# A change to a kernel

A Trainium2 kernel in raw Bass. Each change is traced through the code before it is run; then its result is given, and at the end why.

## The inputs

The reference program's inputs, by name, type and shape:

~~~text
dense_ctx: float32 [512, 16]
ids: int32 [512, 39]
tbl_0: float32 [1000, 16]
tbl_1: float32 [12500, 16]
tbl_2: float32 [1000, 16]
tbl_3: float32 [12500, 16]
tbl_4: float32 [12500, 16]
tbl_5: float32 [12500, 16]
tbl_6: float32 [125000, 16]
tbl_7: float32 [1250, 16]
tbl_8: float32 [125000, 16]
tbl_9: float32 [12500, 16]
tbl_10: float32 [1250, 16]
tbl_11: float32 [12500, 16]
tbl_12: float32 [125000, 16]
tbl_13: float32 [12500, 16]
tbl_14: float32 [1000, 16]
tbl_15: float32 [125000, 16]
tbl_16: float32 [125000, 16]
tbl_17: float32 [1000, 16]
tbl_18: float32 [1250, 16]
tbl_19: float32 [1250, 16]
tbl_20: float32 [125000, 16]
tbl_21: float32 [1000, 16]
tbl_22: float32 [125000, 16]
tbl_23: float32 [12500, 16]
tbl_24: float32 [125000, 16]
tbl_25: float32 [12500, 16]
tbl_26: float32 [1250, 16]
tbl_27: float32 [12500, 16]
tbl_28: float32 [12500, 16]
tbl_29: float32 [1000, 16]
tbl_30: float32 [1000, 16]
tbl_31: float32 [12500, 16]
tbl_32: float32 [125000, 16]
tbl_33: float32 [1000, 16]
tbl_34: float32 [1000, 16]
tbl_35: float32 [12500, 16]
tbl_36: float32 [1250, 16]
tbl_37: float32 [12500, 16]
tbl_38: float32 [125000, 16]
W_top1: float32 [272, 512]
b_top1: float32 [512]
W_top2: float32 [512, 256]
b_top2: float32 [256]
W_top3: float32 [256, 1]
L0_rec_W0: float32 [1521, 128]
L0_rec_W1: float32 [4992, 128]
~~~

## The kernel

This version passes the check below.

~~~python
from contextlib import ExitStack
import concourse.bass as bass
from concourse import mybir
F32 = mybir.dt.float32
F32R = mybir.dt.float32r
BF16 = mybir.dt.bfloat16
I32 = mybir.dt.int32
ALU = mybir.AluOpType
ACT = mybir.ActivationFunctionType
P = 128
B, NF, D, O = 512, 39, 16, 128
CTX, H1, H2 = 16, 512, 256
TILE = 128
TILES = B // TILE
PAIRS = NF * (NF + 1) // 2
KT = -(-PAIRS // P)
REM = PAIRS - (KT - 1) * P
LEAP = 32
R = 3 * NF
COLS = 512
GROUPS = TILE * D // COLS
GB = COLS // D
BB = P // D
SUB = GB // BB
MX = NF + 1
SELS = KT + 1
GS = TILES * GROUPS
M1, M2 = H1 // P, H2 // P
STEP = KT
BACK = STEP - 1
ROWS0 = 2 * NF
TURNED = R + BACK
WIN = BACK + NF + 2 * STEP
EARLY = 32
CHUNKS = 4
NR = 9
NL = 2
NE = 2
CH = GS * CHUNKS
SMALL = 1000
LOOK_T = 2
LOOK_S = 8
LOOK_P = SMALL // LOOK_S
PARTS = 3
def tiles_of(i):
    return (0,) if i == 0 else (2 * i - 1, 2 * i)
def right_index(c):
    return c // CHUNKS * (CHUNKS - 1) + max(c % CHUNKS - 1, 0)
def right_chunk(rc):
    return rc // (CHUNKS - 1) * CHUNKS + 1 + rc % (CHUNKS - 1)
def turns_first(q):
    return q % GROUPS == GROUPS - 1 and q < GS - 1
L2_SHARE = 6
def layer2_part(c):
    t, i = c // (GROUPS * CHUNKS) - 1, c % (GROUPS * CHUNKS) - (CHUNKS + 1)
    if t < 0 or t == TILES - 1 or i < 0:
        return None
    m0 = i * L2_SHARE
    return (t, m0, min(m0 + L2_SHARE, NF)) if m0 < NF else None
def mlp_tile(q):
    return q // GROUPS - 1 if q % GROUPS == GROUPS - 1 and q >= GROUPS else None
def turn_entries():
    tile = [[("tile", t, b) for b in range(4)] for t in range(TILES)]
    e = [[("e", q, 0)] for q in range(GS)]
    z = [[("z", q, j) for j in range(SUB)] for q in range(GS)]
    out = tile[0]
    for q in range(GS):
        out = out + (tile[q // GROUPS + 1] if turns_first(q) else []) + (z[q - 1] if q else []) + e[q]
    return out + z[GS - 1]
def field(m):
    return (m - BACK) % NF
def cin_tower(nc, A, out):
    ctx = ExitStack()
    with ctx:
        def sb(name, shape, dt=F32):
            return ctx.enter_context(nc.sbuf_tensor(name, shape, dt))
        def sem(name):
            return ctx.enter_context(nc.semaphore(name))
        def windows(ap, offset, *dims):
            return bass.AP(ap.tensor, ap.offset + offset, [ap.ap[0]] + [list(d) for d in dims])
        look = [f for f in range(NF) if A[f"tbl_{f}"].shape[0] == SMALL]
        NL1 = len(look)
        look_banks = [look[n:n + 4] for n in range(0, NL1, 4)]
        def gathered(t, f0, f1):
            return sum(1 for f in range(f0, f1) if t >= LOOK_T or f not in look)
        ident = sb("ident", [P, P])
        sel = sb("sel", [NF, SELS, P], BF16)
        pick = sb("pick", [NF, WIN], BF16)
        own = sb("own", [P, BB])
        shift = sb("shift", [NF, R])
        onehot = sb("onehot", [P, SELS, WIN], BF16)
        wr = sb("wr", [R, KT, O])
        w1 = sb("w1", [P, NF, O])
        wt1 = sb("wt1", [P, 2, H1])
        wt1_ctx = sb("wt1_ctx", [CTX, H1])
        wt2 = sb("wt2", [P, M1, H2])
        wt3 = sb("wt3", [P, M2])
        b1 = sb("b1", [P, M1])
        b2 = sb("b2", [P, M2])
        ctx_t = sb("ctx_t", [CTX, B])
        ids = sb("ids", [P, TILES, NF], I32)
        emb = sb("emb", [P, NE, NF * D])
        ext = sb("ext", [P, D, TURNED])
        turned_room = [sb(f"turned{p}", [P, GROUPS, COLS]) for p in range(2)]
        turned = [there[0:TURNED, :, :] for there in turned_room]
        left = [sb(f"left{p}", [R, COLS]) for p in range(NL)]
        prod0 = [sb(f"prod0{p}", [ROWS0, COLS]) for p in range(2)]
        right_all = sb("right", [P, NR * 2, COLS])
        right = [right_all[:, 2 * p:2 * p + 2, :] for p in range(NR)]
        x1_sb = [sb(f"x1_sb{p}", [P, SUB, O]) for p in range(2)]
        diag = [sb(f"diag{p}", [P, SUB, BB, MX]) for p in range(2)]
        z_all = sb("z_sb", [P, 2, MX, TILE])
        z_sb = [z_all[:, p] for p in range(2)]
        look_first = sb("look_first", [LOOK_P, 1], I32)
        look_first_f = sb("look_first_f", [LOOK_P, 1])
        ids_f = sb("ids_f", [P, LOOK_T, NF])
        z_room = [z_all[0:LOOK_P, p, :, :].rearrange("p m b -> p (m b)") for p in range(2)]
        look_tbl = z_room[1][:, 0:NL1 * LOOK_S * D].rearrange("p (n s d) -> p n s d", s=LOOK_S, d=D)
        look_ids = [there.rearrange("p (n b) -> p n b", b=TILE) for there in (
            z_room[1][:, NL1 * LOOK_S * D:NL1 * (LOOK_S * D + TILE)],
            turned_room[1][:, :, :].rearrange("p g c -> p (g c)")[0:LOOK_P, 0:NL1 * TILE])]
        look_parts = z_room[1][:, NL1 * (LOOK_S * D + TILE):NL1 * (LOOK_S * D + TILE) + NL1 * LOOK_S * PARTS * D // 2].bitcast(
            BF16).rearrange("p (n s a d) -> p n s a d", s=LOOK_S, a=PARTS, d=D)
        r2_sb = sb("r2_sb", [P, TILE])
        h1_sb = sb("h1_sb", [P, M1, TILE])
        h2_sb = sb("h2_sb", [P, M2, TILE])
        y_sb = sb("y_sb", [1, B])
        from_ctx = sb("from_ctx", [P, M1, B])
        h1_sum = sb("h1_sum", [P, M1, TILE])
        warm = sb("warm", [1, 1])
        spare = right_all[:, :, :].rearrange("p a b -> p (a b)")
        w0 = spare[:, 0:KT * O]
        w0_mirror = spare[:, KT * O:2 * KT * O]
        look_hot = z_room[0][:, 0:LOOK_S * NL1 * TILE // 2].bitcast(BF16).rearrange("p (s n b) -> p s n b", s=LOOK_S, b=TILE)
        w0_parts = sb("w0_parts", [P, KT, 2, O], F32R)
        place_all = sb("place", [P, 3, STEP * R], F32R)
        place = [place_all[:, p, :] for p in range(3)]
        bank = [ctx.enter_context(nc.psum_tensor(f"bank{n}", [P, 512], F32)) for n in range(8)]
        ps_x = bank[0:2]
        ps_turn = bank[2:5]
        ps_mlp = bank[5]
        ps_left = bank[6:8]
        ps_place = [bank[n][0:R, :].rearrange("r (k h o) -> r k h o", k=2, o=O) for n in range(4)]
        ps_look_ids = bank[4:7]
        ps_look = bank[4:6]
        ps_onehot = bank[7]
        ps_last1 = [bank[n][:, 0:TILE] for n in (6, 7, 0, 1)]
        ps_last2 = bank[2:2 + M2]
        ps_last_y = bank[4]
        turn_order = turn_entries()
        def turn_bank(*entry):
            return ps_turn[turn_order.index(entry) % 3]
        def x_bank(q):
            return ps_x[q % 2]
        s_ids = sem("s_ids")
        s_look_tbl = sem("s_look_tbl")
        s_look_first = sem("s_look_first")
        s_ids_f = sem("s_ids_f")
        s_look_ids = sem("s_look_ids")
        s_look_part = sem("s_look_part")
        s_look_rest = sem("s_look_rest")
        s_look_ids_sb = sem("s_look_ids_sb")
        s_look_hot = sem("s_look_hot")
        s_look = sem("s_look")
        s_look_emb = sem("s_look_emb")
        s_sel = sem("s_sel")
        s_ident = sem("s_ident")
        s_w0 = sem("s_w0")
        s_w1 = sem("s_w1")
        s_ctx_in = sem("s_ctx_in")
        s_wt = sem("s_wt")
        s_ps_onehot = sem("s_ps_onehot")
        s_onehot = sem("s_onehot")
        s_w0_sum = sem("s_w0_sum")
        s_w0_hi = sem("s_w0_hi")
        s_w0_lo = sem("s_w0_lo")
        s_twice = sem("s_twice")
        s_place = sem("s_place")
        s_placed = sem("s_placed")
        s_wr_a = sem("s_wr_a")
        s_wr_d = sem("s_wr_d")
        s_own = sem("s_own")
        s_ones = sem("s_ones")
        s_gather_early = [sem(f"s_gather_early{t}") for t in range(TILES)]
        s_gather = [sem(f"s_gather{t}") for t in range(TILES)]
        s_ext = sem("s_ext")
        s_turn = sem("s_turn")
        s_turned_a = sem("s_turned_a")
        s_turned_d = sem("s_turned_d")
        s_left_in = [sem(f"s_left_in{p}") for p in range(NL)]
        s_right_in = [sem(f"s_right_in{p}") for p in range(NR)]
        s_left_ps = sem("s_left_ps")
        s_shift = sem("s_shift")
        s_left_first = sem("s_left_first")
        s_prod = sem("s_prod")
        s_l1 = sem("s_l1")
        s_x1 = sem("s_x1")
        s_m = sem("s_m")
        s_diag = sem("s_diag")
        s_z = sem("s_z")
        s_z_sb = sem("s_z_sb")
        s_r2 = sem("s_r2")
        s_r2_sb = sem("s_r2_sb")
        s_ctx = sem("s_ctx")
        s_from_ctx = sem("s_from_ctx")
        s_h1_sum = sem("s_h1_sum")
        s_h1 = sem("s_h1")
        s_h1_sb = sem("s_h1_sb")
        s_h2 = sem("s_h2")
        s_h2_sb = sem("s_h2_sb")
        s_y = sem("s_y")
        s_y_sb = sem("s_y_sb")
        s_out = sem("s_out")
        block = ctx.enter_context(nc.Block())
        @block.sync
        def _(sp):
            sp.dma_start(ids[:, :, :], A["ids"].rearrange("(t p) f -> p t f", p=P)).then_inc(s_ids, 16)
            sp.dma_start(ident[:, :], A["ident"]).then_inc(s_ident, 16)
            sp.dma_start(sel[:, :, :], A["sel"][0:NF, :, :].bitcast(BF16)).then_inc(s_sel, 16)
            for j0, j1, f0 in ((0, BACK, NF - BACK), (BACK, BACK + NF, 0), (BACK + NF, WIN, 0)):
                sp.dma_start(pick[:, j0:j1], A["sel_m"][0:NF, f0:f0 + j1 - j0].bitcast(BF16)).then_inc(s_sel, 16)
            sp.dma_start(w0, A["w0"].rearrange("p k o -> p (k o)")).then_inc(s_w0, 16)
            sp.dma_start(w0_mirror, A["w0_mirror"].rearrange("p k o -> p (k o)")).then_inc(s_w0, 16)
            for n, f in enumerate(look):
                sp.dma_start(look_tbl[:, n, :, :], A[f"tbl_{f}"].rearrange("(p s) d -> p s d", s=LOOK_S)).then_inc(s_look_tbl, 16)
            sp.dma_start(wt1_ctx[:, :], A["wt1_ctx"]).then_inc(s_ctx_in, 16)
            sp.dma_start(ctx_t[:, :], A["ctx_t"]).then_inc(s_ctx_in, 16)
            sp.dma_start(b1[:, :], A["b1"]).then_inc(s_ctx_in, 16)
            sp.dma_start(w1[:, :, :], A["w1"]).then_inc(s_w1, 16)
            sp.dma_start(wt1[:, :, :], A["wt1"]).then_inc(s_wt, 16)
            sp.dma_start(wt2[:, :, :], A["wt2"]).then_inc(s_wt, 16)
            sp.dma_start(wt3[:, :], A["wt3"]).then_inc(s_wt, 16)
            sp.dma_start(b2[:, :], A["b2"]).then_inc(s_wt, 16)
            def load_left(q):
                t, g = divmod(q, GROUPS)
                if q > NL:
                    sp.wait_ge(s_left_ps, q - NL)
                for i in range(3):
                    sp.dma_start(left[q % NL][i * NF:(i + 1) * NF, :],
                                 turned[t % 2][BACK + STEP * i:BACK + STEP * i + NF, g, :],
                                 ).then_inc(s_left_in[q % NL], 16)
            def load_right(c):
                q, i = divmod(c, CHUNKS)
                t, g = divmod(q, GROUPS)
                rc = right_index(c)
                if rc >= NR:
                    sp.wait_ge(s_l1, right_chunk(rc - NR) + 1)
                for n, k in enumerate(tiles_of(i)):
                    sp.dma_start(right[rc % NR][0:R, n, :], turned[t % 2][k:k + R, g, :]).then_inc(s_right_in[rc % NR], 16)
            for q in range(GS):
                if q % GROUPS == 0:
                    sp.wait_ge(s_turned_a, 2 * (q // GROUPS + 1))
                    sp.wait_ge(s_turned_d, 2 * (q // GROUPS + 1))
                if q > 0:
                    load_left(q)
                for i in range(1, CHUNKS):
                    load_right(q * CHUNKS + i)
            sp.wait_ge(s_y_sb, TILES)
            sp.dma_start(out.rearrange("b o -> o b"), y_sb[:, :]).then_inc(s_out, 16)
            sp.wait_ge(s_out, 16)
        @block.gpsimd
        def _(pool):
            nc.gpsimd.iota(look_first[:, :], pattern=[[0, 1]], base=0, channel_multiplier=LOOK_S).then_inc(s_look_first, 1)
            pool.wait_ge(s_ids, 16)
            for t in range(TILES):
                if t >= NE:
                    pool.wait_ge(s_ext, 3 * (t - NE + 1))
                for f in range(NF):
                    if gathered(t, f, f + 1) == 0:
                        continue
                    nc.gpsimd.indirect_dma_start(
                        out=emb[:, t % NE, f * D:(f + 1) * D], out_offset=None, in_=A[f"tbl_{f}"],
                        in_offset=bass.IndirectOffsetOnAxis(ap=ids[:, t, f:f + 1], axis=0),
                    ).then_inc(s_gather_early[t] if f < EARLY else s_gather[t], 16)
        def take_turned(copy, t, b):
            return copy(turned[t % 2][:, :, :].rearrange("r g (j d b) -> r d (g j) b", d=D, b=BB)[:, b * 4:(b + 1) * 4, :, :],
                        turn_bank("tile", t, b)[0:TURNED, :].rearrange("r (d n b) -> r d n b", d=4, b=BB))
        @block.scalar
        def _(act):
            def extend(t, f0, f1):
                fields = emb[:, t % NE, :].rearrange("p (f d) -> p d f", d=D)
                thrice = ext[:, :, BACK:TURNED].rearrange("p d (i f) -> p i d f", i=3)
                nc.scalar.copy(thrice[:, :, :, f0:f1], fields[:, :, f0:f1].unsqueeze(1).to_broadcast([P, 3, D, f1 - f0]),
                               ).then_inc(s_ext, 1)
            def extend_early(t):
                if t:
                    act.wait_ge(s_turn, 4 * t)
                if t < LOOK_T:
                    act.wait_ge(s_look_emb, (t + 1) * NL1)
                act.wait_ge(s_gather_early[t], 16 * gathered(t, 0, EARLY))
                extend(t, 0, EARLY)
            def extend_late(t):
                act.wait_ge(s_gather[t], 16 * gathered(t, EARLY, NF))
                extend(t, EARLY, NF)
                nc.scalar.copy(ext[:, :, 0:BACK], emb[:, t % NE, :].rearrange("p (f d) -> p d f", d=D)[:, :, NF - BACK:NF],
                               ).then_inc(s_ext, 1)
            def take_turned_a(t):
                for b in (0, 2):
                    act.wait_ge(s_turn, 4 * t + b + 1)
                    take_turned(nc.scalar.copy, t, b).then_inc(s_turned_a, 1)
            def take_left(q):
                act.wait_ge(s_left_in[q % NL], 48 * ((q + 1) // NL))
                if q >= 2:
                    act.wait_ge(s_prod, (q - 1) * CHUNKS)
                nc.scalar.copy(ps_left[q % 2][0:R, :], left[q % NL][0:R, :]).then_inc(s_left_ps, 1)
            def take_x1(q):
                act.wait_ge(s_l1, (q + 1) * CHUNKS)
                nc.scalar.copy(x1_sb[q % 2][:, :, :],
                               x_bank(q)[:, :].rearrange("p (j o) -> p j o", j=SUB)).then_inc(s_x1, 1)
            def take_z(q, j):
                act.wait_ge(s_z, q * SUB + j + 1)
                t, g = divmod(q, GROUPS)
                b0 = g * GB + j * BB
                nc.scalar.copy(z_sb[t % 2][:, :, b0:b0 + BB].rearrange("n m b -> n b m"),
                               turn_bank("z", q, j)[:, 0:BB * MX].rearrange("n (b m) -> n b m", m=MX)).then_inc(s_z_sb, 1)
            def take_r2(t):
                act.wait_ge(s_r2, t + 1)
                nc.scalar.copy(r2_sb[:, :], ps_mlp[:, 0:TILE]).then_inc(s_r2_sb, 1)
            def take_h1(t):
                act.wait_ge(s_h1_sum, t + 1)
                nc.scalar.activation(h1_sb[:, :, :], h1_sum[:, :, :], ACT.Relu).then_inc(s_h1_sb, 1)
            def take_h2(t):
                act.wait_ge(s_h2, t + 1)
                for m in range(M2):
                    last = nc.scalar.activation(h2_sb[:, m, :], ps_mlp[:, m * TILE:(m + 1) * TILE], ACT.Relu,
                                                bias=b2[:, m:m + 1])
                last.then_inc(s_h2_sb, 1)
            def take_y(t):
                act.wait_ge(s_y, t + 1)
                nc.scalar.copy(y_sb[:, t * TILE:(t + 1) * TILE], ps_mlp[0:1, 0:TILE]).then_inc(s_y_sb, 1)
            act.wait_ge(s_ids, 16)
            nc.scalar.copy(warm[:, :], ids[0:1, 0, 0:1])
            for t in range(LOOK_T):
                act.wait_ge(s_look_ids, (t + 1) * NL1)
                for n, fields in enumerate(look_banks):
                    nc.scalar.copy(look_ids[t][:, 4 * n:4 * n + len(fields), :],
                                   ps_look_ids[n][0:LOOK_P, 0:len(fields) * TILE].rearrange("p (n b) -> p n b", b=TILE),
                                   ).then_inc(s_look_ids_sb, 1)
            act.wait_ge(s_look_tbl, 16 * NL1)
            for i in range(PARTS):
                if i:
                    act.wait_ge(s_look_rest, i)
                nc.scalar.copy(look_parts[:, :, :, i, :], look_tbl[:, :, :, :]).then_inc(s_look_part, 1)
            act.wait_ge(s_w0_sum, 1)
            nc.scalar.copy(w0_parts[:, :, 0, :], w0.rearrange("p (k o) -> p k o", o=O)).then_inc(s_w0_hi, 1)
            act.wait_ge(s_ctx_in, 16 * 3)
            for m in range(M1):
                act.wait_ge(s_ctx, m + 1)
                nc.scalar.activation(from_ctx[:, m, :], bank[m][:, :], ACT.Identity,
                                     bias=b1[:, m:m + 1]).then_inc(s_from_ctx, 1)
            act.wait_ge(s_ident, 16)
            for i in range(3):
                there, off = shift[:, i * NF:(i + 1) * NF], BACK + STEP * i
                nc.scalar.copy(there[:, 0:NF - off], ident[0:NF, off:NF])
                nc.scalar.copy(there[:, NF - off:NF], ident[0:NF, 0:off]).then_inc(s_shift, 1)
            extend_early(0)
            act.wait_ge(s_placed, 2 * KT)
            for n, ps in enumerate(ps_place):
                k0, k1 = 2 * n, min(2 * n + 2, KT)
                nc.scalar.copy(wr[:, k0:k1, :], ps[:, 0:k1 - k0, 0, :]).then_inc(s_wr_a, 1)
            extend_late(0)
            take_turned_a(0)
            act.wait_ge(s_wt, 16 * 4)
            for q in range(GS):
                for i in range(CHUNKS):
                    c = q * CHUNKS + i
                    before = layer2_part(c - 1) if c else None
                    if before and before[2] == NF:
                        take_r2(before[0])
                    if i == 0 and turns_first(q):
                        extend_late(q // GROUPS + 1)
                    if q > 0 and i == 0:
                        take_x1(q - 1)
                    if i == 0 and turns_first(q):
                        take_turned_a(q // GROUPS + 1)
                    if q > 0 and mlp_tile(q - 1) is not None and i == 0:
                        take_h2(mlp_tile(q - 1))
                    if i == 1 and q < GS - 1:
                        take_left(q + 1)
                    if q > 0 and 1 <= i < 3:
                        take_z(q - 1, 2 * i - 2)
                        take_z(q - 1, 2 * i - 1)
                    if q > 0 and mlp_tile(q - 1) is not None and i == 2:
                        take_y(mlp_tile(q - 1))
                    if mlp_tile(q) is not None and i == 2:
                        take_h1(mlp_tile(q))
                    if i == CHUNKS - 1 and turns_first(q + 1):
                        extend_early((q + 1) // GROUPS + 1)
            take_x1(GS - 1)
            take_h2(TILES - 2)
            take_y(TILES - 2)
            for j in range(SUB):
                take_z(GS - 1, j)
            take_r2(TILES - 1)
            for m in range(M1):
                act.wait_ge(s_h1, TILES - 1 + m + 1)
                nc.scalar.activation(h1_sb[:, m, :], ps_last1[m], ACT.Relu, bias=b1[:, m:m + 1]).then_inc(s_h1_sb, 1)
            for m in range(M2):
                act.wait_ge(s_h2, TILES - 1 + m + 1)
                nc.scalar.activation(h2_sb[:, m, :], ps_last2[m][:, 0:TILE], ACT.Relu,
                                     bias=b2[:, m:m + 1]).then_inc(s_h2_sb, 1)
            act.wait_ge(s_y, TILES)
            nc.scalar.copy(y_sb[:, B - TILE:B], ps_last_y[0:1, 0:TILE]).then_inc(s_y_sb, 1)
        @block.vector
        def _(dve):
            def take_turned_d(t):
                for b in (1, 3):
                    dve.wait_ge(s_turn, 4 * t + b + 1)
                    take_turned(nc.vector.tensor_copy, t, b).then_inc(s_turned_d, 1)
            def multiply(c):
                if c >= CH:
                    return
                q, i = divmod(c, CHUNKS)
                t, g = divmod(q, GROUPS)
                if i == 0:
                    if q:
                        dve.wait_ge(s_left_ps, q)
                    else:
                        dve.wait_ge(s_left_first, 1)
                    if q >= 2:
                        dve.wait_ge(s_l1, (q - 2) * CHUNKS + 1)
                    nc.vector.tensor_tensor(prod0[q % 2][:, :], turned[t % 2][0:ROWS0, g, :], ps_left[q % 2][0:ROWS0, :],
                                            ALU.mult).then_inc(s_prod, 1)
                    return
                rc = right_index(c)
                dve.wait_ge(s_right_in[rc % NR], 32 * (rc // NR + 1))
                nc.vector.tensor_tensor(right[rc % NR][0:R], right[rc % NR][0:R],
                                        ps_left[q % 2][0:R, :].unsqueeze(1).to_broadcast([R, 2, COLS]),
                                        ALU.mult).then_inc(s_prod, 1)
            def spread(q, j):
                if j == 0:
                    dve.wait_ge(s_m, q + 1)
                if q >= 2:
                    dve.wait_ge(s_z, (q - 2) * SUB + j + 1)
                e_m = turn_bank("e", q, 0)[:, j * NF:(j + 1) * NF].unsqueeze(1)
                nc.vector.tensor_tensor(diag[q % 2][:, j, :, 0:NF], e_m.to_broadcast([P, BB, NF]),
                                        own[:, :].unsqueeze(2).to_broadcast([P, BB, NF]),
                                        ALU.mult).then_inc(s_diag, 1)
            def add_ctx(t):
                dve.wait_ge(s_h1, t + 1)
                nc.vector.tensor_tensor(h1_sum[:, :, :], ps_mlp[:, :].rearrange("p (m b) -> p m b", m=M1),
                                        from_ctx[:, :, t * TILE:(t + 1) * TILE], ALU.add).then_inc(s_h1_sum, 1)
            def meet(k2):
                r = P if k2 < KT - 1 else REM
                for n, (a, b) in enumerate(((0, k2 + 1), (k2 + 1, 0))):
                    e = 2 * k2 + n
                    if e >= 3:
                        dve.wait_ge(s_placed, e - 2)
                    to = place[e % 3][0:r, :]
                    last = nc.vector.tensor_tensor(to.rearrange("p (k i m) -> p k i m", k=STEP, i=3),
                                                   windows(onehot[0:r, a, :], BACK, (0, STEP), (STEP, 3), (1, NF)),
                                                   windows(ps_onehot[0:r, b * WIN:(b + 1) * WIN], 0,
                                                           (1, STEP), (0, 3), (1, NF)), ALU.mult)
                    if n:
                        last.then_inc(s_twice, 1)
                        dve.wait_ge(s_twice, k2 + 1)
                        last = nc.vector.tensor_tensor(to[:, BACK * R:BACK * R + NF], to[:, BACK * R:BACK * R + NF].bitcast(F32),
                                                       to[:, BACK * R:BACK * R + NF].bitcast(F32), ALU.subtract)
                    last.then_inc(s_place, 1)
            def compare(t, n):
                nc.vector.tensor_scalar(look_hot[:, n, :, :], look_ids[t][:, :, :], float(n), look_first_f[:, :],
                                        ALU.subtract, ALU.is_equal).then_inc(s_look_hot, 1)
            def take_look(t):
                dve.wait_ge(s_look, t + 1)
                for n, f in enumerate(look):
                    nc.vector.tensor_reduce(emb[:, t, f * D:(f + 1) * D],
                                            ps_look[t][:, n * PARTS * D:(n + 1) * PARTS * D].rearrange("b (a d) -> b d a", d=D),
                                            mybir.AxisListType.X, ALU.add).then_inc(s_look_emb, 1)
            dve.wait_ge(s_ids, 16)
            nc.vector.tensor_copy(ids_f[:, :, :], ids[:, 0:LOOK_T, :]).then_inc(s_ids_f, 1)
            dve.wait_ge(s_look_first, 1)
            nc.vector.tensor_copy(look_first_f[:, :], look_first[:, :]).then_inc(s_ids_f, 1)
            dve.wait_ge(s_ident, 16)
            nc.vector.tensor_reduce(own[:, :], ident[:, :].rearrange("p (d c) -> p c d", c=BB), mybir.AxisListType.X,
                                    ALU.add).then_inc(s_own, 1)
            dve.wait_ge(s_own, 1)
            for p in range(2):
                nc.vector.tensor_copy(diag[p][:, :, :, NF:MX],
                                      own[:, :].unsqueeze(1).unsqueeze(3).to_broadcast([P, SUB, BB, 1]),
                                      ).then_inc(s_ones, 1)
            dve.wait_ge(s_ps_onehot, 1)
            nc.vector.tensor_copy(onehot[:, :, :], ps_onehot[:, 0:SELS * WIN].rearrange("p (k f) -> p k f", f=WIN),
                                  ).then_inc(s_onehot, 1)
            dve.wait_ge(s_look_ids_sb, len(look_banks))
            dve.wait_ge(s_ids_f, 2)
            for n in range(LOOK_S):
                compare(0, n)
            for i in range(PARTS - 1):
                dve.wait_ge(s_look_part, i + 1)
                if i == 0:
                    dve.wait_ge(s_look_tbl, 16 * NL1)
                nc.vector.tensor_tensor(look_tbl[:, :, :, :], look_tbl[:, :, :, :], look_parts[:, :, :, i, :],
                                        ALU.subtract).then_inc(s_look_rest, 1)
            dve.wait_ge(s_w0, 16 * 2)
            nc.vector.tensor_tensor(w0, w0, w0_mirror, ALU.add).then_inc(s_w0_sum, 1)
            dve.wait_ge(s_onehot, 1)
            meet(0)
            dve.wait_ge(s_w0_hi, 1)
            dve.wait_ge(s_w0_sum, 1)
            nc.vector.tensor_tensor(w0_parts[:, :, 1, :], w0.rearrange("p (k o) -> p k o", o=O),
                                    w0_parts[:, :, 0, :].bitcast(F32), ALU.subtract).then_inc(s_w0_lo, 1)
            for k2 in range(1, KT):
                meet(k2)
                if k2 == 2:
                    take_look(0)
            dve.wait_ge(s_placed, 2 * KT)
            for n, ps in enumerate(ps_place):
                k0, k1 = 2 * n, min(2 * n + 2, KT)
                dve.wait_ge(s_wr_a, n + 1)
                nc.vector.tensor_tensor(wr[:, k0:k1, :], wr[:, k0:k1, :], ps[:, 0:k1 - k0, 1, :], ALU.add).then_inc(s_wr_d, 1)
            dve.wait_ge(s_look_ids_sb, 2 * len(look_banks))
            for n in range(LOOK_S // 2):
                compare(1, n)
            take_turned_d(0)
            dve.wait_ge(s_from_ctx, M1)
            for c in range(3):
                multiply(c)
            for q in range(GS):
                for i in range(CHUNKS):
                    c = q * CHUNKS + i
                    if q > 0 and i == 0:
                        for j in range(SUB):
                            spread(q - 1, j)
                    if i == 0 and turns_first(q):
                        take_turned_d(q // GROUPS + 1)
                    if i == 2 and mlp_tile(q) is not None:
                        add_ctx(mlp_tile(q))
                    multiply(c + 3)
                    if q == 0:
                        compare(1, LOOK_S // 2 + i)
                    if q == 1 and i == 3:
                        take_look(1)
            for j in range(SUB):
                spread(GS - 1, j)
        @block.tensor
        def _(pe):
            def take_turn(*entry):
                e = turn_order.index(entry)
                if e >= 3:
                    kind, n, j = turn_order[e - 3]
                    if kind == "tile":
                        pe.wait_ge(s_turned_d if j % 2 else s_turned_a, 2 * n + j // 2 + 1)
                    elif kind == "e":
                        pe.wait_ge(s_diag, (n + 1) * SUB)
                    else:
                        pe.wait_ge(s_z_sb, n * SUB + j + 1)
                return turn_bank(*entry)
            def turn_tile(t):
                for b in range(4):
                    ps = take_turn("tile", t, b)
                    if b == 0:
                        pe.wait_ge(s_ext, 3 * (t + 1))
                    for d in range(4):
                        last = nc.tensor.transpose(ps[0:TURNED, d * TILE:(d + 1) * TILE], ext[:, b * 4 + d, :], ident[:, :])
                    last.then_inc(s_turn, 1)
            def layer1(c):
                q, i = divmod(c, CHUNKS)
                x = x_bank(q)
                r = R if i else ROWS0
                if i == 0 and q >= 2:
                    pe.wait_ge(s_x1, q - 1)
                pe.wait_ge(s_prod, c + 1)
                for n, k in enumerate(tiles_of(i)):
                    prod = right[right_index(c) % NR][0:r, n, :] if i else prod0[q % 2][:, :]
                    for j in range(SUB):
                        last = nc.tensor.matmul(x[:, j * O:(j + 1) * O], prod[:, j * P:(j + 1) * P], wr[0:r, k, :],
                                                start=(k == 0 and j == 0), stop=(k == KT - 1 and j == SUB - 1))
                last.then_inc(s_l1, 1)
            def turn_e(q):
                t, g = divmod(q, GROUPS)
                ps = take_turn("e", q, 0)
                for j in range(SUB):
                    last = nc.tensor.transpose(ps[:, j * NF:(j + 1) * NF], turned[t % 2][0:NF, g, j * P:(j + 1) * P],
                                               ident[0:NF, 0:NF])
                last.then_inc(s_m, 1)
            def interact(q, j):
                if j == 0:
                    pe.wait_ge(s_x1, q + 1)
                pe.wait_ge(s_diag, q * SUB + j + 1)
                nc.tensor.matmul(take_turn("z", q, j)[:, 0:BB * MX], x1_sb[q % 2][:, j, :],
                                 diag[q % 2][:, j, :, :].rearrange("p b m -> p (b m)"),
                                 start=True, stop=True).then_inc(s_z, 1)
            def layer2(t, m0, m1):
                if m0 == 0:
                    pe.wait_ge(s_z_sb, (t + 1) * (GROUPS * SUB))
                    if t:
                        pe.wait_ge(s_y_sb, t)
                for m in range(m0, m1):
                    last = nc.tensor.matmul(ps_mlp[:, 0:TILE], w1[:, field(m), :], z_sb[t % 2][:, m, :],
                                            start=(m == 0), stop=(m == NF - 1))
                if m1 == NF:
                    last.then_inc(s_r2, 1)
            def hidden1(t):
                pe.wait_ge(s_r2_sb, t + 1)
                for m in range(M1):
                    o, w = ps_mlp[:, m * TILE:(m + 1) * TILE], slice(m * P, (m + 1) * P)
                    nc.tensor.matmul(o, wt1[:, 0, w], z_sb[t % 2][:, NF, :], start=True, stop=False)
                    last = nc.tensor.matmul(o, wt1[:, 1, w], r2_sb[:, :], start=False, stop=True)
                last.then_inc(s_h1, 1)
            def hidden2(t):
                pe.wait_ge(s_h1_sb, t + 1)
                for m in range(M2):
                    for c in range(M1):
                        last = nc.tensor.matmul(ps_mlp[:, m * TILE:(m + 1) * TILE], wt2[:, c, m * P:(m + 1) * P],
                                                h1_sb[:, c, :], start=(c == 0), stop=(c == M1 - 1))
                last.then_inc(s_h2, 1)
            def output(t):
                pe.wait_ge(s_h2_sb, t + 1)
                for c in range(M2):
                    last = nc.tensor.matmul(ps_mlp[0:1, 0:TILE], wt3[:, c:c + 1], h2_sb[:, c, :],
                                            start=(c == 0), stop=(c == M2 - 1))
                last.then_inc(s_y, 1)
            def broadcast_ids(t):
                for n, f in enumerate(look):
                    nc.tensor.matmul(ps_look_ids[n // 4][0:LOOK_P, n % 4 * TILE:(n % 4 + 1) * TILE],
                                     ids_f[:, t, f:f + 1].to_broadcast([P, LOOK_P]), ident[:, :],
                                     start=True, stop=True).then_inc(s_look_ids, 1)
            def look_up(t):
                for i in range(LOOK_S):
                    pe.wait_ge(s_look_hot, t * LOOK_S + i + 1)
                    for n in range(NL1):
                        last = nc.tensor.matmul(ps_look[t][:, n * PARTS * D:(n + 1) * PARTS * D], look_hot[:, i, n, :],
                                                look_parts[:, n, i, :, :].rearrange("p a d -> p (a d)"),
                                                start=(i == 0 and n == 0), stop=(i == LOOK_S - 1 and n == NL1 - 1))
                last.then_inc(s_look, 1)
            pe.wait_ge(s_ident, 16)
            pe.wait_ge(s_ids_f, 2)
            broadcast_ids(0)
            pe.wait_ge(s_sel, 16 * 4)
            for k in range(SELS):
                last = nc.tensor.matmul(ps_onehot[:, k * WIN:(k + 1) * WIN], sel[:, k, :], pick[:, :],
                                        start=True, stop=True)
            last.then_inc(s_ps_onehot, 1)
            pe.wait_ge(s_look_ids_sb, len(look_banks))
            broadcast_ids(1)
            pe.wait_ge(s_ctx_in, 16 * 3)
            for m in range(M1):
                nc.tensor.matmul(bank[m][:, :], wt1_ctx[:, m * P:(m + 1) * P], ctx_t[:, :],
                                 start=True, stop=True).then_inc(s_ctx, 1)
            pe.wait_ge(s_look_ids_sb, 2 * len(look_banks))
            pe.wait_ge(s_look_part, PARTS)
            look_up(0)
            pe.wait_ge(s_from_ctx, M1)
            pe.wait_ge(s_w0_lo, 1)
            for e in range(2 * KT):
                k2 = e // 2
                r = P if k2 < KT - 1 else REM
                pe.wait_ge(s_place, e + 1)
                for k in range(KT):
                    last = nc.tensor.matmul(ps_place[k // 2][:, k % 2].rearrange("r h o -> r (h o)"),
                                            place[e % 3][0:r, k * R:(k + 1) * R],
                                            w0_parts[0:r, k2, :, :].rearrange("p h o -> p (h o)"),
                                            start=(e == 0 and k % 2 == 0),
                                            stop=(e == 2 * KT - 1 and (k % 2 == 1 or k == KT - 1)))
                last.then_inc(s_placed, 1)
            pe.wait_ge(s_ident, 16)
            pe.wait_ge(s_ones, 2)
            pe.wait_ge(s_wr_d, len(ps_place))
            turn_tile(0)
            pe.wait_ge(s_shift, 3)
            pe.wait_ge(s_turned_a, 2)
            pe.wait_ge(s_turned_d, 2)
            nc.tensor.matmul(ps_left[0][0:R, :], shift[:, :], turned[0][0:NF, 0, :], start=True, stop=True).then_inc(s_left_first, 1)
            pe.wait_ge(s_w1, 16)
            pe.wait_ge(s_wt, 16 * 4)
            for q in range(GS):
                for i in range(CHUNKS):
                    c = q * CHUNKS + i
                    layer1(c)
                    if i == 0 and turns_first(q):
                        turn_tile(q // GROUPS + 1)
                    if q == 1 and i == 0:
                        look_up(1)
                    if q > 0 and 1 <= i < 3:
                        interact(q - 1, 2 * i - 2)
                        interact(q - 1, 2 * i - 1)
                    if i == 3:
                        turn_e(q)
                    part = layer2_part(c)
                    if part:
                        layer2(*part)
                    if i == 1 and mlp_tile(q) is not None:
                        hidden1(mlp_tile(q))
                    if i == 3 and mlp_tile(q) is not None:
                        hidden2(mlp_tile(q))
                    if i == 1 and q > 0 and mlp_tile(q - 1) is not None:
                        output(mlp_tile(q - 1))
            t = TILES - 1
            w1_part = [slice(m * P, (m + 1) * P) for m in range(M1)]
            for m in range(M1 - 1):
                nc.tensor.matmul(ps_last1[m], wt1_ctx[:, w1_part[m]], ctx_t[:, t * TILE:B], start=True, stop=False)
            output(TILES - 2)
            for j in range(SUB):
                interact(GS - 1, j)
            nc.tensor.matmul(ps_last1[M1 - 1], wt1_ctx[:, w1_part[M1 - 1]], ctx_t[:, t * TILE:B], start=True, stop=False)
            layer2(t, 0, NF)
            for m in range(M1):
                nc.tensor.matmul(ps_last1[m], wt1[:, 0, w1_part[m]], z_sb[t % 2][:, NF, :], start=False, stop=False)
            pe.wait_ge(s_r2_sb, TILES)
            for m in range(M1):
                nc.tensor.matmul(ps_last1[m], wt1[:, 1, w1_part[m]], r2_sb[:, :], start=False, stop=True).then_inc(s_h1, 1)
            for m in range(M2):
                for c in range(M1):
                    if m == 0:
                        pe.wait_ge(s_h1_sb, TILES - 1 + c + 1)
                    last = nc.tensor.matmul(ps_last2[m][:, 0:TILE], wt2[:, c, m * P:(m + 1) * P], h1_sb[:, c, :],
                                            start=(c == 0), stop=(c == M1 - 1))
                last.then_inc(s_h2, 1)
            for c in range(M2):
                pe.wait_ge(s_h2_sb, TILES - 1 + c + 1)
                last = nc.tensor.matmul(ps_last_y[0:1, 0:TILE], wt3[:, c:c + 1], h2_sb[:, c, :],
                                        start=(c == 0), stop=(c == M2 - 1))
            last.then_inc(s_y, 1)
_TABLES = [f"tbl_{f}" for f in range(NF)]
def _places():
    return ([[(row, k)] for k in range(KT - 1) for row in range(P)]
            + [[(row + LEAP * place, KT - 1) for place in range(3)] for row in range(REM)])
def _left(row):
    low = 3 * LEAP
    return row % LEAP if row < low else LEAP + (row - low) % (NF - LEAP)
_PAIRS = [(m, n) for n in range(NF) for m in range(n + 1)]
def _first_order():
    return {place: pair for pair, places in zip(_PAIRS, _places()) for place in places}
def _shared_order():
    room = [[] for _ in range(NF)]
    for places in _places():
        room[_left(places[0][0])].append(places)
    taken = [[] for _ in range(NF)]
    def put(pair, tried):
        for m in pair:
            if m not in tried:
                tried.add(m)
                if len(taken[m]) < len(room[m]):
                    taken[m].append(pair)
                    return True
                for other in list(taken[m]):
                    if put(other, tried):
                        taken[m].remove(other)
                        taken[m].append(pair)
                        return True
        return False
    for pair in _PAIRS:
        placed = put(pair, set())
        assert placed
    return {place: (left, n if m == left else m) for left in range(NF)
            for (m, n), places in zip(taken[left], room[left]) for place in places}
def _laid_out(inputs):
    import numpy as np
    a = {name: np.ascontiguousarray(inputs[name]) for name in ["ids"] + _TABLES}
    c = {}
    w = np.asarray(inputs["L0_rec_W0"])
    orders = {"w0": _shared_order(), "w0f": _first_order()}
    for name, order in orders.items():
        rows = np.zeros((P, KT, O), w.dtype)
        mirror = np.zeros((P, KT, O), w.dtype)
        for (row, k), (m, n) in order.items():
            rows[row, k] = w[m * NF + n]
            if m != n:
                mirror[row, k] = w[n * NF + m]
        a[name], a[name + "_mirror"] = rows, mirror
    a["w1"] = np.ascontiguousarray(np.asarray(inputs["L0_rec_W1"]).reshape(NF, O, O).transpose(1, 0, 2))
    wt1 = np.asarray(inputs["W_top1"])
    a["wt1"] = np.ascontiguousarray(wt1[:2 * O].reshape(2, P, H1).transpose(1, 0, 2))
    a["wt1_ctx"] = np.ascontiguousarray(wt1[2 * O:])
    a["wt2"] = np.ascontiguousarray(np.asarray(inputs["W_top2"]).reshape(M1, P, H2).transpose(1, 0, 2))
    a["wt3"] = np.ascontiguousarray(np.asarray(inputs["W_top3"]).reshape(M2, P).T)
    a["b1"] = np.ascontiguousarray(np.asarray(inputs["b_top1"]).reshape(M1, P).T)
    a["b2"] = np.ascontiguousarray(np.asarray(inputs["b_top2"]).reshape(M2, P).T)
    a["ctx_t"] = np.ascontiguousarray(np.asarray(inputs["dense_ctx"]).T)
    one = 0x3F80
    sel = np.zeros((R, SELS, P), np.uint16)
    sel_first = np.zeros((R, 2 * KT, P), np.uint16)
    for part in range(3):
        for row in range(P):
            sel[part * NF + _left(row), 0, row] = one
        for (row, k), pair in orders["w0"].items():
            sel[part * NF + pair[1], k + 1, row] = one
        for (row, k), pair in orders["w0f"].items():
            sel_first[part * NF + pair[1], k, row] = one
            sel_first[part * NF + pair[0], KT + k, row] = one
    c["sel"], c["sel_first"] = sel, sel_first
    sel_m = np.zeros((R, NF), np.uint16)
    for row in range(R):
        sel_m[row, row % NF] = one
    c["sel_m"] = sel_m
    own = np.zeros((P, BB), np.float32)
    own[np.arange(P), np.arange(P) // D] = 1
    c["own"] = own
    c["ident"] = np.eye(P, dtype=np.float32)
    c["ident16"] = np.eye(P, dtype=np.uint16) * one
    a.update(c)
    return a
def kernel(**inputs):
    import concourse.bacc as _bacc
    from concourse.bass_utils import run_bass_kernel_spmd as _run
    nc = _bacc.Bacc("TRN2", target_bir_lowering=False, num_devices=1)
    arrays, args = {}, {}
    for name, a in _laid_out(inputs).items():
        arrays[f"in_{name}"] = a
        args[name] = nc.dram_tensor(f"in_{name}", a.shape, mybir.dt.from_np(a.dtype), kind="ExternalInput").ap()
    y = nc.dram_tensor("out_y", (B, 1), F32, kind="ExternalOutput").ap()
    cin_tower(nc, args, y)
    return _run(nc, [arrays], core_ids=[0]).results[0]["out_y"]
~~~

## The check

Each version is built for the chip and then run in the instruction-level simulator with its race detector on. The run must end, and the outputs must be finite and agree with the reference within bounds. A version can fail by a data race, a semaphore race, a deadlock, NaN or inf, wrong values, a read of memory that it has not written, or a refusal by the build. The simulator fills memory that was never written with NaN and refuses most reads of bytes that still belong to an earlier tile.

## Change 1, to the kernel above

~~~diff
--- before.py
+++ after.py
@@ -22,6 +22,9 @@
 GB = COLS // D
 BB = P // D
 SUB = GB // BB
+HALVES = 2
+HB = BB // HALVES
+HP = P // HALVES
 MX = NF + 1
 SELS = KT + 1
 GS = TILES * GROUPS
@@ -86,7 +89,7 @@
         ident = sb("ident", [P, P])
         sel = sb("sel", [NF, SELS, P], BF16)
         pick = sb("pick", [NF, WIN], BF16)
-        own = sb("own", [P, BB])
+        own = sb("own", [P, HB])
         shift = sb("shift", [NF, R])
         onehot = sb("onehot", [P, SELS, WIN], BF16)
         wr = sb("wr", [R, KT, O])
@@ -108,7 +111,7 @@
         right_all = sb("right", [P, NR * 2, COLS])
         right = [right_all[:, 2 * p:2 * p + 2, :] for p in range(NR)]
         x1_sb = [sb(f"x1_sb{p}", [P, SUB, O]) for p in range(2)]
-        diag = [sb(f"diag{p}", [P, SUB, BB, MX]) for p in range(2)]
+        diag = [sb(f"diag{p}", [P, SUB, HB, MX]) for p in range(2)]
         z_all = sb("z_sb", [P, 2, MX, TILE])
         z_sb = [z_all[:, p] for p in range(2)]
         look_first = sb("look_first", [LOOK_P, 1], I32)
@@ -273,8 +276,8 @@
                         in_offset=bass.IndirectOffsetOnAxis(ap=ids[:, t, f:f + 1], axis=0),
                     ).then_inc(s_gather_early[t] if f < EARLY else s_gather[t], 16)
         def take_turned(copy, t, b):
-            return copy(turned[t % 2][:, :, :].rearrange("r g (j d b) -> r d (g j) b", d=D, b=BB)[:, b * 4:(b + 1) * 4, :, :],
-                        turn_bank("tile", t, b)[0:TURNED, :].rearrange("r (d n b) -> r d n b", d=4, b=BB))
+            return copy(turned[t % 2][:, :, :].rearrange("r g (j d b) -> r d (g j) b", d=D, b=HB)[:, b * 4:(b + 1) * 4, :, :],
+                        turn_bank("tile", t, b)[0:TURNED, :].rearrange("r (d n b) -> r d n b", d=4, b=HB))
         @block.scalar
         def _(act):
             def extend(t, f0, f1):
@@ -310,9 +313,10 @@
             def take_z(q, j):
                 act.wait_ge(s_z, q * SUB + j + 1)
                 t, g = divmod(q, GROUPS)
-                b0 = g * GB + j * BB
-                nc.scalar.copy(z_sb[t % 2][:, :, b0:b0 + BB].rearrange("n m b -> n b m"),
-                               turn_bank("z", q, j)[:, 0:BB * MX].rearrange("n (b m) -> n b m", m=MX)).then_inc(s_z_sb, 1)
+                n, h = divmod(j, HALVES)
+                b0 = g * GB + n * 2 * BB
+                nc.scalar.copy(z_sb[t % 2][:, :, b0:b0 + 2 * BB].rearrange("n m (i h b) -> n h i b m", i=2, h=HALVES)[:, h],
+                               turn_bank("z", q, j)[:, 0:BB * MX].rearrange("n (i b m) -> n i b m", i=2, m=MX)).then_inc(s_z_sb, 1)
             def take_r2(t):
                 act.wait_ge(s_r2, t + 1)
                 nc.scalar.copy(r2_sb[:, :], ps_mlp[:, 0:TILE]).then_inc(s_r2_sb, 1)
@@ -433,8 +437,8 @@
                 if q >= 2:
                     dve.wait_ge(s_z, (q - 2) * SUB + j + 1)
                 e_m = turn_bank("e", q, 0)[:, j * NF:(j + 1) * NF].unsqueeze(1)
-                nc.vector.tensor_tensor(diag[q % 2][:, j, :, 0:NF], e_m.to_broadcast([P, BB, NF]),
-                                        own[:, :].unsqueeze(2).to_broadcast([P, BB, NF]),
+                nc.vector.tensor_tensor(diag[q % 2][:, j, :, 0:NF], e_m.to_broadcast([P, HB, NF]),
+                                        own[:, :].unsqueeze(2).to_broadcast([P, HB, NF]),
                                         ALU.mult).then_inc(s_diag, 1)
             def add_ctx(t):
                 dve.wait_ge(s_h1, t + 1)
@@ -471,12 +475,12 @@
             dve.wait_ge(s_look_first, 1)
             nc.vector.tensor_copy(look_first_f[:, :], look_first[:, :]).then_inc(s_ids_f, 1)
             dve.wait_ge(s_ident, 16)
-            nc.vector.tensor_reduce(own[:, :], ident[:, :].rearrange("p (d c) -> p c d", c=BB), mybir.AxisListType.X,
+            nc.vector.tensor_reduce(own[:, :], ident[:, :].rearrange("p (d c) -> p c d", c=HB), mybir.AxisListType.X,
                                     ALU.add).then_inc(s_own, 1)
             dve.wait_ge(s_own, 1)
             for p in range(2):
                 nc.vector.tensor_copy(diag[p][:, :, :, NF:MX],
-                                      own[:, :].unsqueeze(1).unsqueeze(3).to_broadcast([P, SUB, BB, 1]),
+                                      own[:, :].unsqueeze(1).unsqueeze(3).to_broadcast([P, SUB, HB, 1]),
                                       ).then_inc(s_ones, 1)
             dve.wait_ge(s_ps_onehot, 1)
             nc.vector.tensor_copy(onehot[:, :, :], ps_onehot[:, 0:SELS * WIN].rearrange("p (k f) -> p k f", f=WIN),
@@ -573,13 +577,19 @@
                     last = nc.tensor.transpose(ps[:, j * NF:(j + 1) * NF], turned[t % 2][0:NF, g, j * P:(j + 1) * P],
                                                ident[0:NF, 0:NF])
                 last.then_inc(s_m, 1)
-            def interact(q, j):
-                if j == 0:
+            def interact(q, n):
+                if n == 0:
                     pe.wait_ge(s_x1, q + 1)
-                pe.wait_ge(s_diag, q * SUB + j + 1)
-                nc.tensor.matmul(take_turn("z", q, j)[:, 0:BB * MX], x1_sb[q % 2][:, j, :],
-                                 diag[q % 2][:, j, :, :].rearrange("p b m -> p (b m)"),
-                                 start=True, stop=True).then_inc(s_z, 1)
+                z = [take_turn("z", q, 2 * n + h) for h in range(HALVES)]
+                for i in range(2):
+                    j = 2 * n + i
+                    pe.wait_ge(s_diag, q * SUB + j + 1)
+                    for h in range(HALVES):
+                        rows = slice(h * HP, (h + 1) * HP)
+                        last = nc.tensor.matmul(z[h][:, i * HB * MX:(i + 1) * HB * MX], x1_sb[q % 2][rows, j, :],
+                                                diag[q % 2][rows, j, :, :].rearrange("p b m -> p (b m)"), start=True, stop=True)
+                        if i == 1:
+                            last.then_inc(s_z, 1)
             def layer2(t, m0, m1):
                 if m0 == 0:
                     pe.wait_ge(s_z_sb, (t + 1) * (GROUPS * SUB))
@@ -672,8 +682,7 @@
                     if q == 1 and i == 0:
                         look_up(1)
                     if q > 0 and 1 <= i < 3:
-                        interact(q - 1, 2 * i - 2)
-                        interact(q - 1, 2 * i - 1)
+                        interact(q - 1, i - 1)
                     if i == 3:
                         turn_e(q)
                     part = layer2_part(c)
@@ -690,8 +699,8 @@
             for m in range(M1 - 1):
                 nc.tensor.matmul(ps_last1[m], wt1_ctx[:, w1_part[m]], ctx_t[:, t * TILE:B], start=True, stop=False)
             output(TILES - 2)
-            for j in range(SUB):
-                interact(GS - 1, j)
+            for n in range(SUB // 2):
+                interact(GS - 1, n)
             nc.tensor.matmul(ps_last1[M1 - 1], wt1_ctx[:, w1_part[M1 - 1]], ctx_t[:, t * TILE:B], start=True, stop=False)
             layer2(t, 0, NF)
             for m in range(M1):
~~~

### Trace

**Step 1. Hunks in order.**
- Constants: `HALVES = 2`, `HB = BB // HALVES` = 4, `HP` = 64. The rest stay: BB = 8, SUB = 4, GROUPS = 4, GB = 32, MX = 40.
- `own` goes from [128, 8] to [128, 4].
- `diag` goes from [128, 4, 8, 40] to [128, 4, 4, 40].
- `take_turned`: inner sample run of 4 instead of 8, so `turned` has a new column order.
- `take_z`: new scatter into `z_sb`, reading two 160-column parts of one bank.
- `spread`, the `own` reduce and the ones column: `HB` in place of `BB`.
- `interact(q, n)`: takes two turn banks and issues four 64-row matmuls; two of them increment `s_z`.
- PE loop and tail: `interact(q - 1, i - 1)` and `interact(GS - 1, n)`.

**Step 2. Column order of `turned`.** `"r g (j d b) -> r d (g j) b"` with d=16, b=4 gives j = 8. The strides are j 64, d 4, b 1, g 512. Since 8·64 = 512, g and j merge into 32 steps of 64. The source `"r (d n b)"` with d=4, b=4 gives n = 32 over 512 columns. Both sides are [117, 4, 32, 4], the same rank as before. Sample s = 32g + 4j' + b lands at column 64j' + 4d + b. The four values of b cover all d, so every column of the tile is written.

**Step 3. Do other readers of `turned` depend on the old order?** `load_left`, `load_right`, `multiply` and the shift matmul take all 512 columns of a group elementwise. `layer1` and `turn_e` cut 128-column blocks with `j * P:(j + 1) * P`. Block j now holds subblocks 2j and 2j+1. Its row p is (h = p//64, d = (p%64)//4, b = p%4), for sample 32g + 8j + 4h + b. Products and transposes share this order, so they stay aligned.

**Step 4. `own` and `diag`.** `ident` as `"p (d c) -> p c d"` with c=4 sums 32 entries, so own[p, c] = 1 exactly where p%4 = c. This matches b in step 3. The write through `to_broadcast([P, SUB, HB, 1])` fits `diag[p][:, :, :, NF:MX]`, [128, 4, 4, 1]. `spread` writes [128, 4, 39] from matching broadcasts. Columns 0 to 38 and 39 together fill every byte of `diag` that PE reads; `s_ones` is waited for before the loop, and `s_diag` covers the rest.

**Step 5. The matmuls.** For n=0, i=0, h=1, the stationary operand is `x1_sb[64:128, 0, :]`, [64, 128], and the moving one is `diag[64:128, 0]` flattened to 160. Both start at partition 64, which the Trainium skill's TensorE page allows as a row-tile start, and both are F32. Output is `z[1][:, 0:160]` on partitions 0 to 127, inside one bank. The sum over 64 rows leaves, for each (b, m), the 16 rows with p%4 = b: one sample's d sum. The old 128-row sum also had 16 nonzero terms. Numerically this is the same quantity.

Could `start=True` at i=1 damage columns 0 to 159? It clears written-bits, not data. Nothing accumulates onto either half afterwards, so both survive.

**Step 6. Different row tiles in one bank?** The Trainium skill's PSUM page warns that two row tiles writing one bank × quadrant collide. Here h=0 writes only `z[0]` and h=1 only `z[1]`. `turn_bank` uses index mod 3, and z(q, 2n) and z(q, 2n+1) are neighbours in `turn_order`, for example indices 5 and 6: banks 2 and 0 of `ps_turn`. They always differ. An earlier owner of either bank has been read out before `take_turn` lets PE on, so no older row-tile write is in flight there.

**Step 7. `take_z` mapping.** j=3 gives n=1, h=1, b0 = 32g + 16. The destination steps are i·8, h·4, b·1, m·128, so the sample is 32g + 16 + 8i + 4 + b. PE put block j = 2n+i, half h, at columns 160i + 40b + m of that bank. Step 3 names its sample 32g + 8(2+i) + 4 + b, the same. The pattern has partition plus three free dims on both sides, [128, 2, 4, 40], as `take_turned` already has. Over j=0..3 the samples cover all 32 of the group: n picks 16, h and i pick four each. The source reads 320 written columns.

**Step 8. `s_z` counts.** Per n there are two increments, at i=1 with h=0 then h=1. That is 4 per q, equal to SUB. `take_z(q, 2n)` waits for 4q+2n+1, which is the final write into bank `z[0]`; its i=0 write precedes it on PE. `take_z(q, 2n+1)` waits for the next one. When ACT reads `z[0]`, PE may still write `z[1]`, another bank. The TensorE page states that matmuls complete in program order, across row tiles too.

**Step 9. Is `diag` reused too early?** `spread(q, j)` waits for `(q - 2) * SUB + j + 1`. At q=2, j=0 the value is 1: the i=1,h=0 matmul. Both readers of diag block 0 are the i=0 matmuls, which are earlier. For j=1 the value is 2: i=1,h=1, the last reader of block 1. For j=2, value 3 is past both i=0 matmuls of n=1; for j=3, value 4 is the last. Each is covered, given in-order completion.
`x1_sb[q % 2]` is rewritten after `s_l1` ≥ 4(q+1), and those matmuls follow interact(q-2) on PE.

**Step 10. Can taking both banks first deadlock?** First trip, q=1: z(0,0) is index 5 and waits for tile b=2 (`s_turned_a` ≥ 2); z(0,1) waits for tile b=3 (`s_turned_d` ≥ 2). Both hold. Then n=1: z(0,2) is index 7 and waits for e(0), `s_diag` ≥ 4; `spread(0, 0..3)` needs only `s_m` ≥ 1 from q=0. z(0,3) is index 8 and waits for z(0,0), `s_z_sb` ≥ 1. ACT takes it at i=1, needing only `s_z` ≥ 1 from n=0.
Middle trip, q=3: tiles come before z(2). z(2,0) waits for tile 1, z(2,1) for tile 2, z(2,2) for tile 3, z(2,3) for z(2,0). ACT and DVE copy the tiles in their i=0 parts, and ACT takes z(2,0) at i=1 before n=1 is needed.
Last, GS-1 = 15: z(15,0) and z(15,1) wait for z(14,2) and z(14,3), taken at i=2 of q=15. z(15,2) waits for `s_diag` ≥ 64 from DVE's tail; z(15,3) waits for z(15,0), which ACT reads after `take_y(TILES - 2)`; `output` is issued before interact. No cycle appears.

**Step 11. DVE against PE on the e bank.** e(q) and z(q,2) share a bank, three indices apart when no tiles lie between. `take_turn` waits for all four `s_diag` increments of q before z(q,2) writes. For z(q,0) and z(q,1) the banks differ from that of e. When tiles lie between, tile 2 is the entry three after e and carries the same wait.

**Step 12. Weighing.** The layouts agree from transpose through `z_sb`, storage only shrinks, and the semaphore totals are unchanged. The riskiest access is the partition-64 row-tile matmul next to the partition-0 one; `z[h]`, chosen from neighbouring `turn_bank` entries, keeps their banks apart. The remaining risk is an unseen builder rule on 64-row F32 tiles or a race detector that does not order row tiles. The forecast is a pass.

Verdict before the run: it passes the check (chance of passing: 88 in 100).

### Result

The version passed the check.

## Why change 1 passed

A near version failed with a data race:

~~~text
PsumBankConflict: PSUM bank conflict (core 0): PE WRITE(bank4) and the earlier PE WRITE(bank4) both use PSUM bank 4, partitions 0-31, and nothing orders them: the earlier instruction is PE instruction #334 and engine PE is only synchronized with PE instructions through #249. PSUM collision: two Tensor Engine matmuls from different row tiles (stationary operands at SBUF partitions 0 and 64, tiling mode 64x128) write the same PSUM bank quadrant (partitions 0-127 and 0-127) without ordering. The PE array runs different row tiles of one tiling mode concurrently; on trn2 this is NRT error 1004 (PSUM_COLLISION) at 4 or more fp32 columns per matmul and silently wrong sums at 1-2 columns.
[cut]
~~~

From that version to this one (the hunks that bear on the fault; 2 others are left out):

~~~diff
--- before.py
+++ after.py
@@ -314,7 +314,8 @@
                 act.wait_ge(s_z, q * SUB + j + 1)
                 t, g = divmod(q, GROUPS)
-                b0 = g * GB + j * BB
-                nc.scalar.copy(z_sb[t % 2][:, :, b0:b0 + BB].rearrange("n m b -> n b m"),
-                               turn_bank("z", q, j)[:, 0:BB * MX].rearrange("n (b m) -> n b m", m=MX)).then_inc(s_z_sb, 1)
+                n, h = divmod(j, HALVES)
+                b0 = g * GB + n * 2 * BB
+                nc.scalar.copy(z_sb[t % 2][:, :, b0:b0 + 2 * BB].rearrange("n m (i h b) -> n h i b m", i=2, h=HALVES)[:, h],
+                               turn_bank("z", q, j)[:, 0:BB * MX].rearrange("n (i b m) -> n i b m", i=2, m=MX)).then_inc(s_z_sb, 1)
             def take_r2(t):
                 act.wait_ge(s_r2, t + 1)
@@ -577,14 +578,17 @@
                                                ident[0:NF, 0:NF])
                 last.then_inc(s_m, 1)
-            def interact(q, j):
-                if j == 0:
+            def interact(q, n):
+                if n == 0:
                     pe.wait_ge(s_x1, q + 1)
-                pe.wait_ge(s_diag, q * SUB + j + 1)
-                z = take_turn("z", q, j)
-                for h in range(HALVES):
-                    rows = slice(h * HP, (h + 1) * HP)
-                    last = nc.tensor.matmul(z[:, h * HB * MX:(h + 1) * HB * MX], x1_sb[q % 2][rows, j, :],
-                                            diag[q % 2][rows, j, :, :].rearrange("p b m -> p (b m)"), start=True, stop=True)
-                last.then_inc(s_z, 1)
+                z = [take_turn("z", q, 2 * n + h) for h in range(HALVES)]
+                for i in range(2):
+                    j = 2 * n + i
+                    pe.wait_ge(s_diag, q * SUB + j + 1)
+                    for h in range(HALVES):
+                        rows = slice(h * HP, (h + 1) * HP)
+                        last = nc.tensor.matmul(z[h][:, i * HB * MX:(i + 1) * HB * MX], x1_sb[q % 2][rows, j, :],
+                                                diag[q % 2][rows, j, :, :].rearrange("p b m -> p (b m)"), start=True, stop=True)
+                        if i == 1:
+                            last.then_inc(s_z, 1)
             def layer2(t, m0, m1):
                 if m0 == 0:
~~~

The easiest place to break was the bank written by the two 64-row matmuls. `x1_sb[q % 2][rows, j, :]` starts at partition 0 for h=0 and 64 for h=1, so they are different row tiles.

The line `z = [take_turn("z", q, 2 * n + h) for h in range(HALVES)]` gives each half its own bank. Neighbouring entries differ mod 3: z(0,0) is index 5, `bank[4]`; z(0,1) is index 6, `bank[2]`. Both i writes to a bank come from the same row tile. A bank passes to the other half only after `take_turn` has waited for its reader, as z(0,3) waits for `s_z_sb` ≥ 1.

The near version took one bank, `z = take_turn("z", q, j)`, and wrote both halves to disjoint columns of it, with nothing between them. The message names two PE writes to bank 4 from stationary partitions 0 and 64, likely the z(0,0) pair. The rule comes from the message and from the Trainium skill's PSUM page: different row tiles of one tiling mode must not write one bank quadrant unordered. Disjoint columns do not help.

The regrouping needs the matching `take_z`, which writes `z_sb` through `(i h b)` and picks `[:, h]`; the `s_z` count stays at four per q.

The trace in hindsight. The forecast was right; step 6 decided it, with steps 7 and 8 closing the mapping and the counts.
Step 2, "Both sides are [117, 4, 32, 4]": TURNED = R + BACK = 117 + 6, so the shape is [123, 4, 32, 4].
Step 11, "For z(q,0) and z(q,1) the banks differ from that of e": with tiles between this fails. e(2) is index 14 and z(2,1) index 20, both remainder 2. The pair is still ordered: tile(1, 2), index 17, waits for `s_diag` ≥ 12, and z(2,1) waits for that tile's copy.
The pass settles, for the checker, step 12's doubts about 64-row F32 tiles and about how the race detector treats row tiles. A chip run is not run.

To carry over. When a matmul is split by contraction rows into tiles at partitions 0 and 64, check that the two row tiles of one tiling mode never write one PSUM bank quadrant without a wait or an explicit drain between them, for example by giving each half its own PSUM bank; then recheck the evacuation's index mapping.
